# A change to a kernel

A Trainium2 kernel in Tile. Each change is traced through the code before it is run; then its result is given, and at the end why.

## The inputs

From the reference program:

~~~python
kernel_name = 'mk_adaln_d1_jaxref_r8_f4a0f6'
~~~

The reference program's inputs, by name, type and shape:

~~~text
L0_attn_x: float32 [2, 1024, 256]
L0_attn_Wq: float32 [256, 2048]
L0_attn_bq: float32 [2048]
L0_attn_Wk: float32 [256, 2048]
L0_attn_bk: float32 [2048]
L0_attn_Wv: float32 [256, 2048]
L0_attn_bv: float32 [2048]
L0_attn_Wo: float32 [2048, 256]
L0_attn_bo: float32 [256]
L0_ffn_wq_gate: int32 [704, 256]
L0_ffn_s_gate: float32 [704]
L0_ffn_wq_up: int32 [704, 256]
L0_ffn_s_up: float32 [704]
L0_ffn_wq_down: int32 [256, 704]
L0_ffn_s_down: float32 [256]
L0_c: float32 [2, 256]
L0_wmod: float32 [256, 1536]
~~~

## The kernel

This version passes the check below.

~~~python
from contextlib import ExitStack
import numpy as np
import concourse.bass as bass
import concourse.tile as tile
from concourse import mybir
from concourse.bass import ts
from concourse.masks import make_identity
from concourse._compat import with_exitstack
F32 = mybir.dt.float32
I32 = mybir.dt.int32
AF = mybir.ActivationFunctionType
ALU = mybir.AluOpType
PSUM = bass.MemoryType.PSUM
P = 128
B, S, D = 2, 1024, 256
H, DH = 16, 128
HID = 704
NT = S // P
KC = D // P
HG = 2
NG = H // HG
NF = (HID + P - 1) // P
QB = 512
NB = S // QB
EPS = 1e-5
ZERO_POINT = 128.0
SCALE = DH ** -0.5
MASKED = -1e37
FLT_MAX = float(np.finfo(np.float32).max)
@with_exitstack
def adaln_block(ctx: ExitStack, tc: tile.TileContext, a, cos_d, sin_d, out):
    nc = tc.nc
    pool = lambda name, bufs, **k: ctx.enter_context(tc.tile_pool(name=name, bufs=bufs, **k))
    const = pool("const", 1)
    small = pool("small", 6)
    xnp = pool("xn", 4)
    fpool = pool("f", 2)
    ps_a = pool("ps_a", 2, space=PSUM)
    ps_o = pool("ps_o", 1, space=PSUM)
    ps_y = pool("ps_y", 1, space=PSUM)
    ps_sc = pool("ps_sc", 2, space=PSUM)
    x = [const.tile([P, NT, D], F32, name=f"x{b}") for b in range(B)]
    x_d = a["L0_attn_x"]
    rows = xnp.tile([P, D], F32, tag="xn", name="rows")[:48, :P]
    rows_s = const.tile([2 + 2 * NF, P], F32, name="rows_s")
    row_c = xnp.tile([P, D], F32, tag="xn", name="row_c")[: B * KC, :P]
    R_BQ, R_BK, R_BV = 0, 16, 32
    R_SD, R_SG, R_SU = 0, 2, 2 + NF
    full = (HID // P) * P
    wmod = fpool.tile([P, KC, 6 * D], F32, tag="f", name="wmod")
    def load_wmod(eng, c0, c1):
        for k in range(KC):
            eng.dma_start(wmod[:, k, c0:c1], a["L0_wmod"][k * P : (k + 1) * P, c0:c1])
    nc.scalar.dma_start(row_c, a["L0_c"].rearrange("b (k p) -> (b k) p", p=P))
    load_wmod(nc.scalar, 0, 2 * D)
    for t in range(NT):
        nc.sync.dma_start(x[0][:, t, :], x_d[0, ts(t, P), :])
    ident = const.tile([P, P], F32, name="ident")
    make_identity(nc, ident)
    ones = const.tile([P, P], F32, name="ones")
    nc.gpsimd.memset(ones, 1.0)
    warm = const.tile([P, 1], F32, name="warm")
    nc.scalar.activation(warm, ones[:, :1], AF.Silu)
    for r, name in ((R_BQ, "L0_attn_bq"), (R_BK, "L0_attn_bk"), (R_BV, "L0_attn_bv")):
        nc.scalar.dma_start(rows[r : r + H, :], a[name].rearrange("(h p) -> h p", p=P))
    eps_t = const.tile([P, 1], F32, name="eps_t")
    nc.gpsimd.memset(eps_t, EPS)
    mask = const.tile([P, NT, P], F32, name="mask")
    nc.gpsimd.memset(mask, 0.0)
    nc.gpsimd.affine_select(
        out=mask[:, NT - 1, :],
        in_=mask[:, NT - 1, :],
        compare_op=ALU.is_ge,
        fill=MASKED,
        base=0,
        pattern=[[-1, P]],
        channel_multiplier=1,
    )
    nc.gpsimd.memset(rows_s, 0.0)
    cols = const.tile([P, 48], F32, name="cols")
    cols_s = const.tile([P, 2 + 2 * NF], F32, name="cols_s")
    modT = const.tile([P, 4, KC, B], F32, name="modT")
    gate = {
        (n, b): const.tile([P, D], F32, name=f"g{n}{b}") for n in ("a", "b") for b in range(B)
    }
    bo_bc = const.tile([P, D], F32, name="bo_bc")
    bvacc = const.tile([P, D], F32, name="bvacc")
    sc = const.tile([P, B, KC], F32, name="sc")
    def modulation(which):
        pm = ps_a.tile([P, 512], F32, tag="a", name=f"pm{which}")
        for n in range(2):
            m = 3 * (which // 2) + n
            for f in range(KC):
                at = (n * KC + f) * B
                for k in range(KC):
                    nc.tensor.matmul(
                        pm[:, at : at + B],
                        wmod[:, k, m * D + f * P : m * D + (f + 1) * P],
                        sc[:, :, k],
                        start=(k == 0),
                        stop=(k == KC - 1),
                    )
        nc.vector.tensor_copy(
            modT[:, which : which + 2].rearrange("p n f b -> p (n f b)"), pm[:, : 2 * KC * B]
        )
        nc.vector.tensor_scalar(modT[:, which + 1], modT[:, which + 1], 1.0, None, ALU.add)
    sc_bcs = []
    def gates(n, b):
        if not sc_bcs:
            t = fpool.tile([P, B, KC, P], F32, tag="f", name="sc_bc")
            for b_ in range(B):
                for k in range(KC):
                    nc.gpsimd.tensor_scalar(t[:, b_, k, :], ones, sc[:, b_, k : k + 1], None, ALU.mult)
            sc_bcs.append(t)
        m = {"a": 2, "b": 5}[n]
        pg = ps_a.tile([P, 512], F32, tag="a", name=f"pg_{n}{b}")
        for k in range(KC):
            nc.tensor.matmul(
                pg[:, :D],
                sc_bcs[0][:, b, k, :],
                wmod[:, k, m * D : (m + 1) * D],
                start=(k == 0),
                stop=(k == KC - 1),
            )
        sgn = xnp.tile([P, D], F32, tag="xn", name=f"sgn_{n}{b}")
        nc.vector.tensor_scalar(sgn, pg[:, :D], 0.0, 2.0, ALU.is_ge, ALU.mult)
        mag = xnp.tile([P, D], F32, tag="xn", name=f"mag_{n}{b}")
        nc.vector.tensor_scalar(mag, pg[:, :D], -1.0, None, ALU.mult)
        nc.vector.scalar_tensor_tensor(mag, pg[:, :D], 0.25, mag, ALU.max, ALU.max)
        nc.vector.scalar_tensor_tensor(gate[n, b], sgn, -1.0, mag, ALU.add, ALU.mult)
    def turn_rows(src, name):
        n = src.shape[0]
        pt = ps_a.tile([P, 512], F32, tag="a", name=f"pt_{name}")
        nc.tensor.transpose(pt[:, :n], src, ident[:n, :n])
        return pt[:, :n]
    hpool = pool("hT", 1)
    wpool = pool("w", 2)
    vpool = pool("v", 2)
    qkpool = pool("qk", 2)
    rot = pool("rot", 2)
    ppool = pool("p", 3)
    ptpool = pool("pT", 1)
    opool = pool("attnT", 2)
    cos_t = hpool.tile([P, S], F32, tag="cs0", name="cos_t")
    sin_t = hpool.tile([P, S], F32, tag="cs1", name="sin_t")
    stats = {}
    def ln_stats(b, name, t):
        if t == 0:
            stats[b, name] = (
                small.tile([P, NT, 2], F32, tag="mv", name=f"mv_{name}{b}", bufs=2),
                small.tile([P, NT], F32, tag="rstd", name=f"rstd_{name}{b}", bufs=2),
            )
        st = small.tile([P, 6], F32, tag="st", name=f"st_{name}{b}_{t}")
        nc.vector.bn_stats(st, x[b][:, t, :])
        nc.vector.bn_aggr(stats[b, name][0][:, t, :], st)
    def ln_rstd(b, name, t0, t1):
        mv, rstd = stats[b, name]
        nc.scalar.activation(rstd[:, t0:t1], mv[:, t0:t1, 1], AF.Sqrt, bias=eps_t)
        nc.vector.reciprocal(rstd[:, t0:t1], rstd[:, t0:t1])
    xns = {}
    def ln_scale(b, name, blk):
        mv, rstd = stats[b, name]
        for t in range(4 * blk, 4 * blk + 4):
            xn = xnp.tile([P, D], F32, tag="xn", name=f"xn_{name}{b}_{t}")
            nc.vector.tensor_scalar(
                xn, x[b][:, t, :], mv[:, t, 0:1], rstd[:, t : t + 1], ALU.subtract, ALU.mult
            )
            xns[b, name, t] = xn
    def ln_turn(b, name, blk, which, dest):
        for f in range(KC):
            pt = ps_a.tile([P, 512], F32, tag="a", name=f"ptx_{name}{b}_{blk}_{f}")
            for j in range(4):
                nc.tensor.transpose(
                    pt[:, ts(j, P)], xns[b, name, 4 * blk + j][:, ts(f, P)], ident
                )
            nc.vector.tensor_scalar(
                dest[:, f, :],
                pt,
                modT[:, which + 1, f, b : b + 1],
                modT[:, which, f, b : b + 1],
                ALU.mult,
                ALU.add,
            )
    wT = {n: const.tile([P, KC, HID], F32, name=f"w{n}T") for n in ("gate", "up")}
    wdT = [const.tile([P, NF, D], F32, name=f"wdT{b}") for b in range(B)]
    deqs = {}
    def ffn_weight_load(n, r_s):
        raw = fpool.tile([P, NF, D], I32, tag="f", name=f"raw_{n}")
        src = a[f"L0_ffn_wq_{n}"]
        nc.scalar.dma_start(raw[:, : NF - 1, :], src[:full].rearrange("(c p) d -> p c d", p=P))
        nc.scalar.dma_start(raw[: HID - full, NF - 1, :], src[full:])
        deq = fpool.tile([P, NF, D], F32, tag="f", name=f"deq_{n}")
        for c in range(NF):
            m = min(P, HID - c * P)
            nc.gpsimd.tensor_scalar(
                deq[:m, c, :],
                raw[:m, c, :],
                -ZERO_POINT,
                cols_s[:m, r_s + c : r_s + c + 1],
                ALU.add,
                ALU.mult,
            )
        deqs[n] = deq
    def ffn_weight_turn(n, k):
        for c0, c1 in ((0, 4), (4, NF)):
            pt = ps_a.tile([P, 512], F32, tag="a", name=f"ptw_{n}{k}{c0}")
            for c in range(c0, c1):
                m = min(P, HID - c * P)
                nc.tensor.transpose(
                    pt[:, (c - c0) * P : (c - c0) * P + m], deqs[n][:m, c, ts(k, P)], ident[:m, :m]
                )
            w = min(c1 * P, HID) - c0 * P
            nc.scalar.copy(wT[n][:, k, c0 * P : c0 * P + w], pt[:, :w])
    def ffn_down_load():
        raw = fpool.tile([P, KC, HID], I32, tag="f", name="raw_down")
        nc.scalar.dma_start(raw, a["L0_ffn_wq_down"].rearrange("(k p) h -> p k h", p=P))
        deq = fpool.tile([P, KC, NF * P], F32, tag="f", name="deq_down")
        nc.gpsimd.memset(deq[:, :, HID:], 0.0)
        for k in range(KC):
            nc.gpsimd.tensor_scalar(
                deq[:, k, :HID],
                raw[:, k, :],
                -ZERO_POINT,
                cols_s[:, R_SD + k : R_SD + k + 1],
                ALU.add,
                ALU.mult,
            )
        deqs["down"] = deq
    def ffn_down_turn(c0):
        pt = ps_a.tile([P, 512], F32, tag="a", name=f"ptw_down{c0}")
        for c in range(c0, c0 + 2):
            for k in range(KC):
                nc.tensor.transpose(
                    pt[:, (c - c0) * D + k * P : (c - c0) * D + (k + 1) * P],
                    deqs["down"][:, k, ts(c, P)],
                    ident,
                )
        for b in range(B):
            nc.vector.tensor_tensor(
                wdT[b][:, c0 : c0 + 2, :],
                pt.rearrange("p (c d) -> p c d", c=2),
                gate["b", b].unsqueeze(1).to_broadcast([P, 2, D]),
                ALU.mult,
            )
    hT = {}
    def load_proj(b, g):
        w = {}
        for n in ("q", "k", "v"):
            t = wpool.tile([P, KC, HG * DH], F32, tag=f"w{n}", name=f"w{n}_{b}{g}")
            nc.sync.dma_start(
                t, a[f"L0_attn_W{n}"][:, ts(g, HG * DH)].rearrange("(k p) n -> p k n", p=P)
            )
            w[n] = t
        weights[b, g] = w
    def load_out(b, g):
        t = wpool.tile([P, HG, D], F32, tag="wo", name=f"wo_{b}{g}")
        nc.sync.dma_start(
            t, a["L0_attn_Wo"][ts(g, HG * DH), :].rearrange("(h p) d -> p h d", p=P)
        )
        if b == 0:
            for h in range(HG):
                c = R_BV + g * HG + h
                bw = small.tile([P, D], F32, tag="bw", name=f"bw_{g}{h}", bufs=2)
                nc.gpsimd.tensor_scalar(bw, t[:, h, :], cols[:, c : c + 1], None, ALU.mult)
                nc.gpsimd.tensor_tensor(bvacc, bvacc, bw, ALU.add)
        for h in range(HG):
            nc.gpsimd.tensor_tensor(t[:, h, :], t[:, h, :], gate["a", b], ALU.mult)
        weights[b, g]["o"] = t
    gbo = {}
    def bias_row():
        pb = ps_y.tile([P, 512], F32, tag="y", name="pbias")
        nc.tensor.matmul(pb[:, :D], ones, bvacc, start=True, stop=True)
        nc.vector.tensor_tensor(bo_bc, pb[:, :D], bo_bc, ALU.add)
        for b in range(B):
            gbo[b] = const.tile([P, D], F32, name=f"gbo{b}")
            nc.gpsimd.tensor_tensor(gbo[b], gate["a", b], bo_bc, ALU.mult)
    def add_bias(b, t):
        nc.gpsimd.tensor_tensor(x[b][:, t, :], x[b][:, t, :], gbo[b], ALU.add)
    vs, qks, outs, dens, rdens, probs, pTs = {}, {}, {}, {}, {}, {}, {}
    weights = {}
    def project_v(b, g, t):
        if t == 0:
            vs[b, g] = vpool.tile([P, NT, HG * DH], F32, tag="v", name=f"v_{b}{g}")
        pv = ps_a.tile([P, 512], F32, tag="a", name=f"pv_{b}{g}{t}")
        for j in range(2):
            n, r = divmod(t + j, QB // P)
            for k in range(KC):
                nc.tensor.matmul(
                    pv[:, ts(j, HG * DH)],
                    hT[b, n][:, k, ts(r, P)],
                    weights[b, g]["v"][:, k, :],
                    start=(k == 0),
                    stop=(k == KC - 1),
                )
        nc.scalar.copy(vs[b, g][:, t : t + 2, :].rearrange("p t d -> p (t d)"), pv)
    def project_qk(u, s, n):
        b, g, h = u
        head = g * HG + h
        if n == 0:
            qks[u, s] = qkpool.tile([P, S], F32, tag=f"{s}T", name=f"{s}T_{b}{g}{h}")
        dst = qks[u, s]
        pq = ps_a.tile([P, 512], F32, tag="a", name=f"p{s}_{b}{g}{h}{n}")
        for k in range(KC):
            nc.tensor.matmul(
                pq,
                weights[b, g][s][:, k, ts(h, DH)],
                hT[b, n][:, k, :],
                start=(k == 0),
                stop=(k == KC - 1),
            )
        c = (R_BQ if s == "q" else R_BK) + head
        sl, half = ts(n, QB), DH // 2
        r1 = rot.tile([P, QB], F32, tag="r1", name=f"r1_{s}{b}{g}{h}{n}")
        for to, of in ((slice(0, half), slice(half, DH)), (slice(half, DH), slice(0, half))):
            nc.scalar.activation(r1[to], pq[of], AF.Identity, bias=cols[of, c : c + 1])
        nc.vector.scalar_tensor_tensor(
            dst[:, sl], pq, cols[:, c : c + 1], cos_t[:, sl], ALU.add, ALU.mult
        )
        nc.gpsimd.tensor_tensor(r1, r1, sin_t[:, sl], ALU.mult)
        nc.gpsimd.tensor_tensor(dst[:, sl], dst[:, sl], r1, ALU.add)
    def score(u, i):
        b, g, h = u
        tag = f"{b}{g}{h}{i}"
        qT, kT = qks[u, "q"], qks[u, "k"]
        L = (i + 1) * P
        if i == 0:
            dens[u] = small.tile([P, NT], F32, tag="den", name=f"den_{tag}", bufs=3)
            rdens[u] = small.tile([P, NT], F32, tag="rden", name=f"rden_{tag}", bufs=3)
        ps = ps_sc.tile([P, S], F32, tag="sc", name=f"ps_{tag}")
        for c in range(0, L, 512):
            e = min(L, c + 512)
            nc.tensor.matmul(ps[:, c:e], qT[:, ts(i, P)], kT[:, c:e], start=True, stop=True)
        nmax = small.tile([P, 1], F32, tag="nmax", name=f"nmax_{tag}")
        nc.vector.tensor_tensor_reduce(
            ps[:, :L],
            ps[:, :L],
            mask[:, NT - 1 - i :, :].rearrange("p t k -> p (t k)"),
            -SCALE,
            FLT_MAX,
            ALU.add,
            ALU.min,
            nmax,
        )
        return ps, nmax
    def expo(u, i, ps, nmax):
        b, g, h = u
        tag = f"{b}{g}{h}{i}"
        L = (i + 1) * P
        p = ppool.tile([P, S], F32, tag="p", name=f"p_{tag}")
        nc.scalar.activation(
            p[:, :L], ps[:, :L], AF.Exp, bias=nmax, scale=-1.0, accum_out=dens[u][:, i : i + 1]
        )
        probs[u, i] = p
    t32 = [const.tile([P, 4, 4, 4 * (j + 1), 32], F32, name=f"t32_{j}") for j in range(NB)]
    def turned(u, i):
        b, g, h = u
        blk, j = divmod(i, 4)
        p = probs.pop((u, i))
        nc.vector.transpose(
            t32[blk][:, :, j, : i + 1, :].rearrange("p c k b -> p k c b"),
            p[:, : (i + 1) * P].rearrange("p (k c a) -> p k c a", c=4, a=32),
        )
        if j < 3:
            return
        pT = ptpool.tile(
            [P, 4, 4, 4 * (blk + 1), 32], F32, tag=f"pT{blk}", name=f"pT_{b}{g}{h}{blk}"
        )
        pTs[u, blk] = pT
        for c in range(4):
            for r in range(4):
                nc.sync.dma_start(pT[ts(c, 32), r], t32[blk][ts(r, 32), c])
    pos = {}
    def values(u, blk, k0, k1):
        b, g, h = u
        if blk == 0 and k0 == 0:
            outs[u] = opool.tile([P, S], F32, tag="o", name=f"o_{b}{g}{h}")
        if k0 == 0:
            pos[u, blk] = ps_o.tile([P, 512], F32, tag="o", name=f"po_{b}{g}{h}{blk}")
        po = pos[u, blk]
        last = 4 * blk + 3
        pT = pTs[u, blk].rearrange("p r i k b -> p i r k b")
        for k in range(k0, k1):
            off = max(0, k - 4 * blk)
            nc.tensor.matmul(
                po[:, off * P :],
                vs[b, g][:, k, ts(h, DH)],
                pT[:, off:, :, k, :],
                start=(k == 0),
                stop=(k == last),
            )
        if k1 == last + 1:
            nc.scalar.copy(outs[u][:, ts(blk, QB)], po)
    def project_out(u, t):
        b, g, h = u
        if t % 4 == 0:
            nc.vector.reciprocal(rdens[u][:, t : t + 4], dens[u][:, t : t + 4])
        py = ps_y.tile([P, 512], F32, tag="y", name=f"py_{b}{g}{h}{t}")
        nc.tensor.matmul(
            py[:, :D], outs[u][:, ts(t, P)], weights[b, g]["o"][:, h, :], start=True, stop=True
        )
        nc.vector.scalar_tensor_tensor(
            x[b][:, t, :], py[:, :D], rdens[u][:, t : t + 1], x[b][:, t, :], ALU.mult, ALU.add
        )
    h2s, gTs = {}, {}
    def new_h2(b, blk):
        tag = (f"hT{blk}", f"cs{blk}")[b]
        h2s[b, blk] = hpool.tile([P, KC, QB], F32, tag=tag, name=f"h2_{b}{blk}")
        return h2s[b, blk]
    def hidden(b, blk, c):
        if c == 0:
            gTs[b, blk] = fpool.tile([P, NF, QB], F32, tag="f", name=f"gT_{b}{blk}")
        m = min(P, HID - c * P)
        pg = ps_sc.tile([P, S], F32, tag="sc", name=f"pgu_{b}{blk}{c}")
        for j, n in enumerate(("gate", "up")):
            for k in range(KC):
                nc.tensor.matmul(
                    pg[:m, ts(j, QB)],
                    wT[n][:, k, c * P : c * P + m],
                    h2s[b, blk][:, k, :],
                    start=(k == 0),
                    stop=(k == KC - 1),
                )
        sg = ppool.tile([P, QB], F32, tag="p", name=f"sg_{b}{blk}{c}")
        nc.scalar.activation(sg[:m], pg[:m, :QB], AF.Silu)
        nc.vector.tensor_tensor(gTs[b, blk][:m, c, :], sg[:m], pg[:m, QB:], ALU.mult)
    def down(b, blk, j):
        t = blk * 4 + j
        pd = ps_y.tile([P, 512], F32, tag="y", name=f"pd_{b}{t}")
        for c in range(NF):
            m = min(P, HID - c * P)
            nc.tensor.matmul(
                pd[:, :D],
                gTs[b, blk][:m, c, ts(j, P)],
                wdT[b][:m, c, :],
                start=(c == 0),
                stop=(c == NF - 1),
            )
        yo = rot.tile([P, D], F32, tag="r1", name=f"yo_{b}{t}")
        nc.vector.tensor_tensor(yo, pd[:, :D], x[b][:, t, :], ALU.add)
        nc.sync.dma_start(out[b, ts(t, P), :], yo)
    units = [(b, g, h) for b in range(B) for g in range(NG) for h in range(HG)]
    N = len(units)
    def extras(n, i):
        if n == 0 and i in (4, 6):
            gates("a", i // 2 - 2)
            if i == 4:
                load_out(0, 0)
        if n == 1 and i in (1, 4):
            gates("b", i // 4)
        if n == 1 and i == 7:
            modulation(2)
        if n == 2 and i == 1:
            nc.vector.tensor_copy(cols_s, turn_rows(rows_s, "rows_s"))
        if n == 2 and i == 4:
            nc.gpsimd.dma_start(
                x[1], x_d[1].rearrange("(t p) d -> p t d", p=P)
            )
        if n == 3 and i == 2:
            ffn_weight_load("gate", R_SG)
        if n == 4 and i in (1, 5):
            ffn_weight_turn("gate", i // 4)
        if n == 5 and i == 2:
            ffn_weight_load("up", R_SU)
        if n == 6 and i in (1, 5):
            ffn_weight_turn("up", i // 4)
        if n == 7 and i == 2:
            ffn_down_load()
        if n == 8 and i in (1, 3, 5):
            ffn_down_turn(i - 1)
        if n == 13:
            ln_stats(1, "a", i)
        if n == 14 and i == 1:
            ln_rstd(1, "a", 0, NT)
        if n == 14 and i in (3, 6):
            ln_scale(1, "a", i // 3 - 1)
        if n == 14 and i in (5, 7):
            blk = i // 2 - 2
            hT[1, blk] = hpool.tile([P, KC, QB], F32, tag=f"hT{blk}", name=f"hT1_{blk}")
            ln_turn(1, "a", blk, 0, hT[1, blk])
        if n == 14 and i == 2:
            bias_row()
        if n == 15:
            add_bias(0, i)
        if n == 20:
            add_bias(1, i)
        if n == 28:
            ln_stats(0, "b", i)
        if n == 29 and i == 1:
            ln_rstd(0, "b", 0, NT)
        if n == 30 and i in (4, 6):
            ln_scale(0, "b", i // 2 - 2)
        if n == 30 and i in (5, 7):
            blk = i // 2 - 2
            ln_turn(0, "b", blk, 2, new_h2(0, blk))
    with tc.manual_schedule():
        load_proj(0, 0)
        for t_d, t in ((cos_d, cos_t), (sin_d, sin_t)):
            nc.scalar.dma_start(t[:, :QB], t_d[:, :QB])
        pc = turn_rows(row_c, "row_c")
        nc.scalar.activation(sc.rearrange("p b k -> p (b k)"), pc, AF.Silu)
        modulation(0)
        nc.vector.tensor_copy(cols, turn_rows(rows, "rows"))
        for blk in range(NB):
            hT[0, blk] = hpool.tile([P, KC, QB], F32, tag=f"hT{blk}", name=f"hT0_{blk}")
            for t in range(4 * blk, 4 * blk + 4):
                ln_stats(0, "a", t)
            ln_rstd(0, "a", 4 * blk, 4 * blk + 4)
            ln_scale(0, "a", blk)
            ln_turn(0, "a", blk, 0, hT[0, blk])
            for s in ("q", "k"):
                project_qk(units[0], s, blk)
            if blk == 0:
                for t_d, t in ((cos_d, cos_t), (sin_d, sin_t)):
                    nc.sync.dma_start(t[:, QB:], t_d[:, QB:])
                load_wmod(nc.sync, 2 * D, 6 * D)
        for t in (0, 2):
            project_v(0, 0, t)
        nc.gpsimd.memset(bvacc, 0.0)
        for t in t32:
            nc.gpsimd.memset(t, 0.0)
        nc.gpsimd.dma_start(rows_s[R_SD : R_SD + 2, :], a["L0_ffn_s_down"].rearrange("(k p) -> k p", p=P))
        for r, name in ((R_SG, "L0_ffn_s_gate"), (R_SU, "L0_ffn_s_up")):
            nc.gpsimd.dma_start(rows_s[r : r + NF - 1, :], a[name][:full].rearrange("(k p) -> k p", p=P))
            nc.gpsimd.dma_start(
                rows_s[r + NF - 1 : r + NF, : HID - full],
                a[name][full:].rearrange("(k p) -> k p", k=1),
            )
        nc.gpsimd.dma_start(
            bo_bc, a["L0_attn_bo"].rearrange("(o d) -> o d", o=1).to_broadcast([P, D])
        )
        for n, u in enumerate(units):
            b, g, h = u
            prev = units[n - 1] if n else None
            nxt = units[n + 1] if n + 1 < N else None
            nb, ng = (b, g + 1) if g + 1 < NG else (b + 1, 0)
            more = nb < B
            for i in range(NT):
                ps, nmax = score(u, i)
                if i >= 1:
                    turned(u, i - 1)
                elif prev:
                    turned(prev, NT - 1)
                expo(u, i, ps, nmax)
                if i < 4 and n > 1:
                    project_out(units[n - 2], 4 + i)
                if i >= 4 and prev:
                    project_out(prev, i - 4)
                if i in (1, 3, 4, 6) and nxt:
                    project_qk(nxt, *{1: ("q", 0), 3: ("k", 0), 4: ("q", 1), 6: ("k", 1)}[i])
                if i in (5, 6) and prev:
                    values(prev, 1, 4 * (i - 5), 4 * (i - 4))
                if i == 7:
                    values(u, 0, 0, 4)
                if i in (0, 2):
                    if h == 0:
                        project_v(b, g, 4 + i)
                    elif more:
                        project_v(nb, ng, i)
                extras(n, i)
                if i == 3 and h == 0 and more:
                    load_proj(nb, ng)
                if i == 5 and h == 1 and more:
                    load_out(nb, ng)
        u, prev = units[-1], units[-2]
        turned(u, 7)
        for c in range(4):
            hidden(0, 0, c)
            project_out(prev, 4 + c)
            project_out(u, c)
        values(u, 1, 0, 8)
        hidden(0, 0, 4)
        for t in range(4, NT):
            project_out(u, t)
            if t == 5:
                hidden(0, 0, 5)
        hidden(0, 1, 0)
        for t in range(NT):
            ln_stats(1, "b", t)
        ln_rstd(1, "b", 0, NT)
        ln_scale(1, "b", 0)
        for c in range(1, NF):
            hidden(0, 1, c)
            if c < 5:
                down(0, 0, c - 1)
        ln_turn(1, "b", 0, 2, new_h2(1, 0))
        ln_scale(1, "b", 1)
        for c in range(NF):
            hidden(1, 0, c)
            if c in (1, 2, 3, 4):
                down(0, 1, c - 1)
        ln_turn(1, "b", 1, 2, new_h2(1, 1))
        for c in range(NF):
            hidden(1, 1, c)
            if c in (1, 2, 3, 4):
                down(1, 0, c - 1)
        for j in range(4):
            down(1, 1, j)
_INS = [
    "L0_attn_x", "L0_attn_Wq", "L0_attn_bq", "L0_attn_Wk", "L0_attn_bk", "L0_attn_Wv",
    "L0_attn_bv", "L0_attn_Wo", "L0_attn_bo", "L0_ffn_wq_gate", "L0_ffn_s_gate",
    "L0_ffn_wq_up", "L0_ffn_s_up", "L0_ffn_wq_down", "L0_ffn_s_down", "L0_c", "L0_wmod",
]
def _rotary_tables():
    f = np.float32
    inv = f(1.0) / f(10000.0) ** (np.arange(0, DH, 2, dtype=f) / f(DH))
    pos = np.outer(np.arange(S, dtype=f), inv).T
    cos, sin = np.cos(pos), np.sin(pos)
    return (
        np.ascontiguousarray(np.concatenate([cos, cos]).astype(f)),
        np.ascontiguousarray(np.concatenate([-sin, sin]).astype(f)),
    )
def kernel(**inputs):
    import concourse.bacc as bacc
    from concourse.bass_utils import run_bass_kernel_spmd
    nc = bacc.Bacc(
        "TRN2", target_bir_lowering=False, num_devices=1, dynamic_dma_scratch_size=4096
    )
    arrays, args = {}, {}
    def given(name, v):
        v = np.ascontiguousarray(v)
        arrays[name] = v
        return nc.dram_tensor(name, v.shape, mybir.dt.from_np(v.dtype), kind="ExternalInput").ap()
    for name in _INS:
        args[name] = given(f"in_{name}", inputs[name])
    cos, sin = _rotary_tables()
    cos_d, sin_d = given("rotary_cos", cos), given("rotary_sin", sin)
    out = nc.dram_tensor("out_0", (B, S, D), F32, kind="ExternalOutput").ap()
    with tile.TileContext(nc) as tc:
        adaln_block(tc, args, cos_d, sin_d, out)
    r = run_bass_kernel_spmd(nc, [arrays], core_ids=[0])
    return r.results[0]["out_0"]
~~~

## The check

Each version is built for the chip and then run in the instruction-level simulator with its race detector on. The run must end, and the outputs must be finite and agree with the reference within bounds. A version can fail by a data race, a semaphore race, a deadlock, NaN or inf, wrong values, a read of memory that it has not written, or a refusal by the build. The simulator fills memory that was never written with NaN and refuses most reads of bytes that still belong to an earlier tile. Tile gives a tile its slot at its first write; tiles of one tag take their slots in the order in which the code first writes them, while other ready work may be reordered; a deadlock over slots is found when the kernel is built.

## Change 1, to the kernel above

~~~diff
--- before.py
+++ after.py
@@ -100,8 +100,12 @@
                         start=(k == 0),
                         stop=(k == KC - 1),
                     )
+        pms[which] = pm
+    pms = {}
+    def shift_scale(which):
         nc.vector.tensor_copy(
-            modT[:, which : which + 2].rearrange("p n f b -> p (n f b)"), pm[:, : 2 * KC * B]
+            modT[:, which : which + 2].rearrange("p n f b -> p (n f b)"),
+            pms[which][:, : 2 * KC * B],
         )
         nc.vector.tensor_scalar(modT[:, which + 1], modT[:, which + 1], 1.0, None, ALU.add)
     sc_bcs = []
@@ -153,13 +157,14 @@
         st = small.tile([P, 6], F32, tag="st", name=f"st_{name}{b}_{t}")
         nc.vector.bn_stats(st, x[b][:, t, :])
         nc.vector.bn_aggr(stats[b, name][0][:, t, :], st)
-    def ln_rstd(b, name, t0, t1):
+    def ln_sqrt(b, name, t0, t1):
         mv, rstd = stats[b, name]
         nc.scalar.activation(rstd[:, t0:t1], mv[:, t0:t1, 1], AF.Sqrt, bias=eps_t)
-        nc.vector.reciprocal(rstd[:, t0:t1], rstd[:, t0:t1])
     xns = {}
     def ln_scale(b, name, blk):
         mv, rstd = stats[b, name]
+        sl = ts(blk, 4)
+        nc.vector.reciprocal(rstd[:, sl], rstd[:, sl])
         for t in range(4 * blk, 4 * blk + 4):
             xn = xnp.tile([P, D], F32, tag="xn", name=f"xn_{name}{b}_{t}")
             nc.vector.tensor_scalar(
@@ -449,6 +454,7 @@
             gates("b", i // 4)
         if n == 1 and i == 7:
             modulation(2)
+            shift_scale(2)
         if n == 2 and i == 1:
             nc.vector.tensor_copy(cols_s, turn_rows(rows_s, "rows_s"))
         if n == 2 and i == 4:
@@ -470,7 +476,7 @@
         if n == 13:
             ln_stats(1, "a", i)
         if n == 14 and i == 1:
-            ln_rstd(1, "a", 0, NT)
+            ln_sqrt(1, "a", 0, NT)
         if n == 14 and i in (3, 6):
             ln_scale(1, "a", i // 3 - 1)
         if n == 14 and i in (5, 7):
@@ -486,7 +492,7 @@
         if n == 28:
             ln_stats(0, "b", i)
         if n == 29 and i == 1:
-            ln_rstd(0, "b", 0, NT)
+            ln_sqrt(0, "b", 0, NT)
         if n == 30 and i in (4, 6):
             ln_scale(0, "b", i // 2 - 2)
         if n == 30 and i in (5, 7):
@@ -498,21 +504,30 @@
             nc.scalar.dma_start(t[:, :QB], t_d[:, :QB])
         pc = turn_rows(row_c, "row_c")
         nc.scalar.activation(sc.rearrange("p b k -> p (b k)"), pc, AF.Silu)
+        for t in range(4):
+            ln_stats(0, "a", t)
+        ln_sqrt(0, "a", 0, 4)
         modulation(0)
-        nc.vector.tensor_copy(cols, turn_rows(rows, "rows"))
+        for t in range(4, 6):
+            ln_stats(0, "a", t)
+        ln_scale(0, "a", 0)
         for blk in range(NB):
             hT[0, blk] = hpool.tile([P, KC, QB], F32, tag=f"hT{blk}", name=f"hT0_{blk}")
-            for t in range(4 * blk, 4 * blk + 4):
-                ln_stats(0, "a", t)
-            ln_rstd(0, "a", 4 * blk, 4 * blk + 4)
-            ln_scale(0, "a", blk)
-            ln_turn(0, "a", blk, 0, hT[0, blk])
-            for s in ("q", "k"):
-                project_qk(units[0], s, blk)
-            if blk == 0:
-                for t_d, t in ((cos_d, cos_t), (sin_d, sin_t)):
-                    nc.sync.dma_start(t[:, QB:], t_d[:, QB:])
-                load_wmod(nc.sync, 2 * D, 6 * D)
+        shift_scale(0)
+        ln_turn(0, "a", 0, 0, hT[0, 0])
+        nc.vector.tensor_copy(cols, turn_rows(rows, "rows"))
+        for s in ("q", "k"):
+            project_qk(units[0], s, 0)
+        for t in range(6, NT):
+            ln_stats(0, "a", t)
+        ln_sqrt(0, "a", 4, NT)
+        ln_scale(0, "a", 1)
+        ln_turn(0, "a", 1, 0, hT[0, 1])
+        for t_d, t in ((cos_d, cos_t), (sin_d, sin_t)):
+            nc.sync.dma_start(t[:, QB:], t_d[:, QB:])
+        load_wmod(nc.sync, 2 * D, 6 * D)
+        for s in ("q", "k"):
+            project_qk(units[0], s, 1)
         for t in (0, 2):
             project_v(0, 0, t)
         nc.gpsimd.memset(bvacc, 0.0)
@@ -576,7 +591,7 @@
         hidden(0, 1, 0)
         for t in range(NT):
             ln_stats(1, "b", t)
-        ln_rstd(1, "b", 0, NT)
+        ln_sqrt(1, "b", 0, NT)
         ln_scale(1, "b", 0)
         for c in range(1, NF):
             hidden(0, 1, c)
~~~

### Trace

1. The hunks in order.
   - `modulation` keeps its matmuls and stores `pms[which] = pm`. A new `shift_scale` does the copy from PSUM (tag "a" of `ps_a`, 2 slots) to `modT` and the +1.
   - `ln_rstd` becomes `ln_sqrt`, without its reciprocal.
   - `ln_scale` takes the reciprocal on `rstd[:, ts(blk, 4)]`, 4 columns.
   - `modulation(2)` is followed by `shift_scale(2)`.
   - The calls for (1,"a"), (0,"b") and (1,"b") are renamed.
   - The prologue is reordered: stats and sqrt for tiles 0–3, `modulation(0)`, stats 4–5, `ln_scale(0,"a",0)`, both `hT` allocations, `shift_scale(0)`, `ln_turn` of block 0, then the `cols` copy from `turn_rows(rows, "rows")`, projections, then block 1. This touches tag "xn" (4 slots), tag "a" (2 slots), `cols`, `modT` and tags hT0/hT1.
   - The last `ln_rstd` is renamed.

2. Names. `pms = {}` stands after the `def modulation` body but before any call, so the closure finds it. `shift_scale(0)` reads `pms[0]`, set by `modulation(0)` earlier in the prologue. The same holds for 2. The slice `pms[which][:, : 2 * KC * B]` is 8 columns, and `modulation` writes `at` = 0, 2, 4, 6, each two wide, so all 8 are written. No unwritten read arises here.

3. Reciprocal. Is any rstd column inverted twice or never? For (0,"a"), `ln_sqrt` covers 0–4 and then 4–8, while `ln_scale` blocks 0 and 1 invert 0–4 and 4–8. For (1,"a"), one sqrt over 0–8 is followed by `ln_scale` at i=3 (blk 0) and i=6 (blk 1). For (0,"b"), i=4 gives 0 and i=6 gives 1. For (1,"b"), `ln_scale(1,"b",0)` and `ln_scale(1,"b",1)` both run after the sqrt. Each column is inverted exactly once, before its `tensor_scalar` reads it, and both touch a tracked tile. Values are unchanged.

4. Stats. Block 0 uses `ln_stats` t=0..3, where t=0 makes `mv` and `rstd`. Tiles 4, 5 and then 6, 7 follow, all before `ln_sqrt(0, "a", 4, NT)`. Tag "st" has 6 slots and each `st` is consumed by the next instruction, `bn_aggr`. Nothing is held.

5. Tag "xn" in the prologue, by first write. The pool is `xnp = pool("xn", 4)`.
   - `row_c`: first written by `nc.scalar.dma_start(row_c, ...)`.
   - `rows`: first written by the DMA loop `nc.scalar.dma_start(rows[r : r + H, :], ...)`.
   - Then xn_a0_0, xn_a0_1, xn_a0_2 and xn_a0_3, from `ln_scale(0, "a", 0)`.

   That is six tiles for four slots. `row_c` is released by its transpose in `pc = turn_rows(row_c, "row_c")`, which comes ahead of everything. So xn_0 and xn_1 take the two free slots and xn_2 takes `row_c`'s. What frees a slot for xn_3?

6. The candidates are the holders `rows`, xn_0, xn_1 and xn_2. The last reader of `rows` is the transpose in `turn_rows(rows, "rows")`. In the earlier text that call stood directly after `modulation(0)`, ahead of `ln_scale`. In the new text it stands after `ln_turn(0, "a", 0, 0, hT[0, 0])`. The last readers of xn_0, xn_1 and xn_2 are the transposes with f=1 in that same `ln_turn`. So every release lies behind something in `ln_turn` or after it.

7. `ln_turn` by hand, block 0.
   - f=0: four TensorE transposes into `pt`, j=0..3. The j=3 one reads `xns[0, "a", 3]`, that is xn_3, which is not yet written because it has no slot.
   - f=1: xn_0..2 are read again, then xn_3.
   - Next on TensorE comes the transpose of `rows`.

   In written order, TensorE stops at f=0, j=3 waiting for VectorE's write of xn_3. VectorE waits for a slot that only a later TensorE transpose frees: f=1, j=0 for xn_0, or the `rows` transpose. The Trainium skill's PSUM page says matmuls start and complete in program order, so no later transpose on that queue overtakes. This is a cycle.

8. Could reordering of ready work break the cycle? The prologue is under `tc.manual_schedule()`, whose rules are not printed, so the looser case is tested. The `rows` transpose has its input and `ident` ready early, but its output is `pt_rows`, tag "a" of `ps_a`, 2 slots. First writes of that tag go in code order: pt_row_c, pm0, ptx f=0, ptx f=1, pt_rows.
   - ptx f=0 takes pt_row_c's slot after the Silu reads it.
   - ptx f=1 takes pm0's after `shift_scale(0)`.
   - pt_rows then needs ptx f=0 released, and that needs its `tensor_scalar` over the whole `pt`, hence the j=3 transpose, hence xn_3.

   Pulling `rows` forward is therefore closed by the PSUM tag.

9. Could xn_0 be released instead by pulling f=1, j=0 ahead of f=0, j=3? In a free order, ptx f=1 may get a slot and transpose xn_0, after which xn_0 has no reader left. However, the slot order is code order and the skipped transpose sits later on the same engine; that escape exists only if the scheduler moves work across, and `with tc.manual_schedule():` names the contrary. Step 7 holds for the written order.

10. Remaining places. The move of `cols` is still ahead of its first reader, `project_qk`, which takes `cols[of, c : c + 1]`. `hT[0, 1]` is allocated early but first written in `ln_turn(0, "a", 1, ...)`, and nothing reads it before. Block 1's xn tiles would reuse slots freed by block 0's transposes, which precede them. pm0 stays held from `modulation(0)` to `shift_scale(0)`, and no other tag "a" tile is written in between. The cos/sin second halves are loaded ahead of the block 1 projections that read `cos_t[:, sl]`. The `wmod` columns past 2D first reach `gates`, later on.

11. Weighing. No race, stale read or arithmetic change turned up. The decisive fault is the move of `turn_rows(rows, "rows")` behind `ln_turn` while `rows` still occupies one of four "xn" slots: xn_3 cannot get a slot before TensorE passes a transpose that reads xn_3. The only loophole is a scheduler free to run the f=1 transposes early. The forecast is a deadlock over slots, most likely found at build.

Verdict before the run: it deadlocks (chance of passing: 4 in 100).

### Result

The version deadlocked.

~~~text
DeadlockException: Deadlock detected!
Tile xn_a0_3_208 (needed by I-209, InstTensorScalarPtr from kernel.py::170) is waiting for a slot of tag 'xn' of pool 'xn' (bufs=4); all of that tag's slots are held by rows_81, xn_a0_0_202, xn_a0_1_204, xn_a0_2_206.
If the tiles on a line above must be live at the same time, raise bufs= for their tag or give some of them another tag.
  line 643, in kernel: with tile.TileContext(nc) as tc:
~~~

## Trying a fix

Step 7 found this cycle. The message's waiting tile xn_a0_3_208 and its four holders, rows_81, xn_a0_0_202, xn_a0_1_204 and xn_a0_2_206, match steps 5 to 7. The repair must let `turn_rows(rows, "rows")` run before `ln_scale(0, "a", 0)`; moving it needs no further SBUF space.

~~~diff
--- before.py
+++ after.py
@@ -511,4 +511,5 @@
         for t in range(4, 6):
             ln_stats(0, "a", t)
+        nc.vector.tensor_copy(cols, turn_rows(rows, "rows"))
         ln_scale(0, "a", 0)
         for blk in range(NB):
@@ -516,5 +517,4 @@
         shift_scale(0)
         ln_turn(0, "a", 0, 0, hT[0, 0])
-        nc.vector.tensor_copy(cols, turn_rows(rows, "rows"))
         for s in ("q", "k"):
             project_qk(units[0], s, 0)
~~~

The transposes of `row_c` and `rows` now precede all four xn writes, so four slots suffice. The new risk is tag "a" with two slots: pm0 holds one until `shift_scale(0)`, while pt_rows takes the one of pt_row_c and frees it after the `cols` copy. The f=0 tile of `ln_turn` takes that slot, the f=1 tile takes the one of pm0. Both releases precede their users, and later groups of four xn tiles are turned before the next group, so a pass is likely. Chance of passing: 95 in 100.

The patched version passed the check.

The run confirms that the patched version no longer deadlocks and passes as a whole; it was not run on a chip. The patch cures the fault. It gives up the later place of the `cols` copy, now ahead of block 0's scaling on VectorE. "The repair must let" is too strong: where SBUF has space for it, a further slot or a tag of its own for `rows` would also break the cycle, as the message suggests. The printed code shows no other place to mend.

## Why change 1 failed

The deciding rule comes from the check's text, together with TensorE keeping the written order as in step 7: a tile gets its slot at its first write, and tiles of one tag are first written in code order. A full tag therefore needs a release that does not depend on the tile still waiting. Before change 1, the turn of `rows` stood ahead of `ln_scale`, so its slot came free without any transpose of block 0.

On a chip. The build stops while the instructions are being ordered, so no program exists and nothing reaches a chip.

The trace in hindsight. Steps 5 to 7 decided it, and they hold; step 8, whose slot order matches the code, closed the escape through PSUM.

Step 9 rested on the name `tc.manual_schedule()`, whose rules are not printed. The message settles that doubt for this build: no reordering rescued it. The checks of `pms`, the reciprocal and the stats were not reached in the failing build; the patched version keeps those lines and passes with them.

To carry over. When a tile's last reader is moved past a loop that fills the same pool tag, count the tag's live tiles against `bufs` and check that at least one release does not wait, through its data, another slot or its engine's queue, for the tile without a slot. When that reader's result takes a PSUM slot, do the same count for the PSUM tag.
